# A change to a kernel

A Trainium2 kernel in raw Bass. Each change is traced through the code before it is run; then its result is given, and at the end why.

## The inputs

From the reference program:

~~~python
kernel_name = 'mk_decoder_postln_d2_seqx_r8_577a51'
~~~

The reference program's inputs, by name, type and shape:

~~~text
x: float32 [8, 256, 128]
ctx_1024: float32 [8, 512, 128]
L0_attn_ln_att_g: float32 [128]
L0_attn_ln_att_b: float32 [128]
L0_attn_ln_ffn_g: float32 [128]
L0_attn_ln_ffn_b: float32 [128]
L0_attn_att_time_decay: float32 [128]
L0_attn_att_time_first: float32 [128]
L0_attn_att_mix_k: float32 [128]
L0_attn_att_mix_v: float32 [128]
L0_attn_att_mix_r: float32 [128]
L0_attn_att_wk: float32 [128, 128]
L0_attn_att_wv: float32 [128, 128]
L0_attn_att_wr: float32 [128, 128]
L0_attn_att_wo: float32 [128, 128]
L0_attn_ffn_mix_k: float32 [128]
L0_attn_ffn_mix_r: float32 [128]
L0_attn_ffn_wk: float32 [128, 512]
L0_attn_ffn_wv: float32 [512, 128]
L0_attn_ffn_wr: float32 [128, 128]
L0_xattn_q_w: float32 [128, 128]
L0_xattn_k_w: float32 [128, 128]
L0_xattn_norm_w: float32 [128]
L0_xattn_gate_w: float32 [128, 128]
L0_xattn_gate_b: float32 [128]
L0_ffn_Wr: float32 [8, 128]
L0_ffn_W1: float32 [8, 128, 512]
L0_ffn_b1: float32 [8, 512]
L0_ffn_Wo: float32 [512, 128]
L0_ffn_bo: float32 [128]
L0_ffn_gamma: float32 [128]
L0_ffn_beta: float32 [128]
L1_attn_W_attn: float32 [128, 384]
L1_attn_b_attn: float32 [384]
L1_attn_W_proj: float32 [128, 128]
L1_attn_b_proj: float32 [128]
L1_xattn_Wq: float32 [1024, 128]
L1_xattn_bq: float32 [1024]
L1_xattn_Wk: float32 [1024, 128]
L1_xattn_bk: float32 [1024]
L1_xattn_Wv: float32 [1024, 128]
L1_xattn_bv: float32 [1024]
L1_xattn_Wo: float32 [128, 1024]
L1_ffn_Wr: float32 [128, 8]
L1_ffn_br: float32 [8]
L1_ffn_W1: float32 [8, 128, 512]
L1_ffn_b1: float32 [8, 512]
L1_ffn_W2: float32 [8, 512, 128]
L1_ffn_b2: float32 [8, 128]
~~~

## The kernel

This version passes the check below. Parts that the changes do not touch are left out, as marked.

~~~python
from contextlib import ExitStack
import concourse.bass as bass
from concourse import mybir
F32 = mybir.dt.float32
BF16 = mybir.dt.bfloat16
U32 = mybir.dt.uint32
ALU = mybir.AluOpType
ACT = mybir.ActivationFunctionType
AX = mybir.AxisListType
P = 128
D = 128
BATCH, SEQ, CTX = 8, 256, 512
GROUP = 2
ITERS = BATCH // GROUP
TOK = GROUP * SEQ
TT = TOK // P
# ... lines 17 to 22 left out
NH, HD = 16, 8
CB = 8
STRIPS, QUAD = 4, 4
# ... lines 26 to 31 left out
SLOTS = E * CAP
SB = (SLOTS + P - 1) // P
MASKED = -1.0e30
# ... lines 35 to 48 stand in the diff
V_ORDER = ((5, 0), (5, 1), (6, 0), (6, 1), (7, 0), (7, 1), (0, 0), (0, 1),
           (1, 0), (1, 1), (4, 0), (4, 1), (3, 0), (2, 1), (2, 0), (3, 1))
def decoder_kernel(
# ... lines 52 to 54 left out
    q_w, k_w, norm_w, gate_w, gate_b,
    m0_wr, m0_w1, m0_b1, m0_wo, m0_bo, m0_gamma, m0_beta,
    a1_w, a1_b, a1_wp, a1_bp,
    x1_wq, x1_bq, x1_wk, x1_bk, x1_wv, x1_bv, x1_wo,
    m1_wr, m1_br, m1_w1, m1_b1, m1_w2, m1_b2,
    out,
):
    with ExitStack() as stack:
        def sb(name, shape, dt=F32):
            return stack.enter_context(nc.sbuf_tensor(name, shape, dt))
        def semaphore(name):
            return stack.enter_context(nc.semaphore(name))
# ... lines 67 to 79 left out
        wattn = sb("wattn", [P, 3 * D])
        wproj = sb("wproj", [P, D])
        xwT = sb("xwT", [P, 4, PAIRS, D])
        wr1 = sb("wr1", [P, E])
        w1b = sb("w1b", [P, E, LIN])
        w2b = sb("w2b", [P, E, HT, D])
        col_rows = sb("col_rows", [N_COL, D])
        cols = sb("cols", [P, N_COL])
        decay_w = sb("decay_w", [P, 1])
        decay_e = sb("decay_e", [P, 1])
# ... lines 90 to 99 stand in the diff
        before = sb("before", [P, P], BF16)
        ones_bf = sb("ones_bf", [P, P], BF16)
        ones = sb("ones", [1, P])
        pick = sb("pick", [E, E, P], BF16)
        head_mask = sb("head_mask", [P, NH])
        quad_mask = sb("quad_mask", [P, QUAD])
# ... lines 106 to 143 left out
        XT = sb("XT", [P, TOK])
# ... lines 145 to 175 left out
        qT, kT = sb("qT", [P, TOK]), sb("kT", [P, TOK])
        V = sb("V", [P, TT, D])
# ... lines 178 to 180 left out
        km = [km_both[:, i * QUAD * P:(i + 1) * QUAD * P] for i in range(2)]
# ... lines 182 to 189 left out
        XTg = ctx_rest[:, 0:GROUP * P].rearrange("p (b h c) -> p b h c", b=GROUP, c=CB)
        Vg = ctx_rest[:, 0:GROUP * P].rearrange("p (b d) -> p b d", b=GROUP)
        Vgb = ctx_rest[:, GROUP * P:2 * GROUP * P].rearrange("p (b h d) -> p b h d", b=GROUP, d=HD)
# ... lines 193 to 204 left out
        KV_HOMES = {
            0: (as_row(X0), qpT[:, :], as_row(nTok), as_row(alpha)),
            1: tuple(big2[:, i, :] for i in range(HT)),
            2: (as_row(rf), qT[:, :], kT[:, :], as_row(V)),
# ... lines 209 to 236 left out
        zk, zv, zr = by_seq(qT[:, :]), by_seq(kT[:, :]), by_seq(qpT[:, :])
        dT, kS, vS = by_seq(flat(O)), by_seq(nT[:, :]), by_seq(flat(V))
# ... lines 239 to 241 left out
        ps = stack.enter_context(nc.psum_tensor("ps", [P, 8, 512], F32))
# ... lines 243 to 246 left out
        def tiles(i):
            return ps[:, i, :].rearrange("p (t d) -> p t d", t=TT)
# ... lines 249 to 257 left out
        b1_loaded, b1_split, b1_placed = semaphore("b1_loaded"), semaphore("b1_split"), semaphore("b1_placed")
        consts_ready = semaphore("consts_ready")
# ... lines 260 to 265 stand in the diff
        var_ready, rstd_ready = semaphore("var_ready"), semaphore("rstd_ready")
        p_ready, tnum_ready = semaphore("p_ready"), semaphore("tnum_ready")
# ... lines 268 to 292 left out
        qkv_ps, qk_ready, v_ready = semaphore("qkv_ps"), semaphore("qk_ready"), semaphore("v_ready")
        km_first, km_ready = semaphore("km_first"), semaphore("km_ready")
# ... lines 295 to 297 left out
        xg_ready, g_arg, g_exp = (semaphore(n) for n in ("xg_ready", "g_arg", "g_exp"))
# ... lines 299 to 324 left out
            (xw_raw[:, 2, :, :], half(x1_wv, D)),
            (xw_raw[:, 3, :, :], x1_wo.rearrange("p (j f) -> p j f", f=P)),
# ... lines 327 to 333 stand in the diff
        for row, v in ((R_LNG, ln_att_g), (R_LNB, ln_att_b), (R_FLNG, ln_ffn_g), (R_FLNB, ln_ffn_b),
                       (R_DECAY, time_decay), (R_FIRST, time_first), (R_MK, mix_k), (R_MV, mix_v),
                       (R_MR, mix_r), (R_FMK, ffn_mix_k), (R_FMR, ffn_mix_r), (R_NORMW, norm_w)):
            first_rows.append((col_rows[row:row + 1, :], one_row(v)))
# ... lines 338 to 344 stand in the diff
            (col_rows[R_B2:R_B2 + E, :], m1_b2),
# ... lines 346 to 352 stand in the diff
            return cols[:, i:i + 1]
        weight_turns = [([col_rows[0:N_FIRST, :]], cols[:, 0:N_FIRST]), ([col_rows[:, :]], cols[:, N_FIRST:N_COL])]
# ... lines 355 to 360 left out
        broadcast_rows = [(rows[0:1, lo:min(lo + 512, N_ROW)], row_bc[:, lo:min(lo + 512, N_ROW)])
# ... lines 362 to 378 left out
        def _(sp):
            def load_x(it):
                sp.dma_start(X0[:, :, :], at(x_v, it)).then_inc(x_loaded, 16)
            def load_ctx(it):
                sp.dma_start(ctx[:, :, :], at(ctx_v, it)).then_inc(ctx_loaded, 16)
            def store(it):
                sp.wait_ge(out_ready, it * GROUP + GROUP)
                sp.dma_start(at(out_v, it), Y[:, :, :]).then_inc(out_stored, 16)
            load_x(0)
            for dst, src in mix_loads:
                sp.dma_start(dst, src).then_inc(mix_loaded, 16)
            for dst, src in rec_loads:
                sp.dma_start(dst, src).then_inc(rec_loaded, 16)
            for dst, src in loads:
# ... lines 393 to 398 stand in the diff
            sp.dma_start(b1_parts[E:2 * E, :], b1_mid[:, :]).then_inc(b1_placed, 16)
            sp.dma_start(b1_parts[2 * E:3 * E, :], b1_low[:, :]).then_inc(b1_placed, 16)
            with sp.Fori(0, ITERS - 1) as it:
                sp.wait_ge(o_ps, it * (PAIRS * GROUP) + GROUP)
                load_x(it + 1)
                sp.wait_ge(o_ps, it * (PAIRS * GROUP) + 4 * GROUP)
                load_ctx(it + 1)
                store(it)
            for seq in range(GROUP):
                r = slice(seq * QT, (seq + 1) * QT)
                sp.wait_ge(out_ready, (ITERS - 1) * GROUP + seq + 1)
                sp.dma_start(at(out_v, ITERS - 1)[:, r, :], Y[:, r, :]).then_inc(out_stored, 16)
            sp.wait_ge(out_stored, 16 * (ITERS + 1) + 1)
        @block.tensor
        def _(pe):
            def keep_awake(b, count):
                for _ in range(count):
                    pe.transpose(ps[:, b, 2 * P:3 * P], ident[:, :], ident[:, :])
# ... lines 417 to 424 left out
            def turn_x(it, n, between=0):
                for seq in range(GROUP):
                    if seq:
                        keep_awake(6, between)
# ... lines 429 to 432 left out
            def token_major(b, lhs, w):
                for t in range(TT):
                    last = pe.matmul(ps[:, b, t * D:(t + 1) * D], lhs[:, t * P:(t + 1) * P], w, start=True, stop=True)
                return last
            def token_major_seq(b, lhs, w, seq):
                for t in range(seq * QT, (seq + 1) * QT):
                    last = pe.matmul(ps[:, b, t * D:(t + 1) * D], lhs[:, t * P:(t + 1) * P], w, start=True, stop=True)
                return last
            def set_up(n):
# ... lines 442 to 445 left out
                if step < N_TURNS:
                    for g, src in enumerate(weight_turns[step][0]):
# ... lines 448 to 461 left out
            keep_awake(5, 20)
# ... lines 463 to 482 left out
            def rec_attend(n):
                pe.wait_ge(wkv_ready, n + 1)
                token_major(4, rec[:, :, :].rearrange("p b s -> p (b s)"), wo[:, :]).then_inc(att_ps, 1)
# ... lines 486 to 492 left out
            def rec_gate(n):
                pe.wait_ge(mix_ready, n * 3 + 3)
                pe.wait_ge(kf_relu, n * HT + 2)
                token_major(7, zr[:, :, :].rearrange("p b s -> p (b s)"), fwr[:, :]).then_inc(rf_ps, 1)
# ... lines 497 to 524 left out
            def first_recurrent(n):
# ... lines 526 to 533 left out
                keep_awake(5, 26)
# ... lines 535 to 541 left out
                pe.wait_ge(ctxT_ready, n * 2 + 1)
                project_k(5, 0, 0)
                first_turn(2)
# ... lines 545 to 555 stand in the diff
                project_k(6, 1, 0)
                pe.wait_ge(rf_ready, it + 1)
# ... lines 558 to 614 left out
                token_major(7, XT, gwT[:, :]).then_inc(gate_ps, 1)
# ... lines 616 to 632 left out
            def mixture_top1(it):
# ... lines 634 to 638 left out
                for t in range(TT):
                    if t == QT:
                        turned_x_read(it, 2, 1)
                    last = pe.matmul(ps[:, 1, t * E:(t + 1) * E], XT[:, t * P:(t + 1) * P], wr0T[:, :],
# ... lines 643 to 699 left out
            def project_q(it, j, b):
                pe.matmul(bank(b), xwT[:, 0, j, :], XT[:, :], start=True, stop=True).then_inc(q_ps, 1)
# ... lines 702 to 714 left out
            def sparse_attention(it):
# ... lines 716 to 719 left out
                turned_x_read(it, 3, 0)
                pe.matmul(ps[:, 1, 0:SEQ], wattn[:, 0:D], XT[:, 0:SEQ], start=True, stop=True)
                turned_x_read(it, 3, 1)
# ... lines 723 to 734 stand in the diff
                        t = b * QT + 1
                        last = pe.matmul(ps[:, 4, b * P:(b + 1) * P], qT[:, t * P:(t + 1) * P], far_keys[:, b, :],
                                         start=True, stop=True)
                    last.then_inc(far_ps, 1)
                def mask_scores(u):
                    if u >= 2:
                        pe.wait_ge(s_arg, it * UNITS + u - 1)
                    for s in (2 * (u % 2), 2 * (u % 2) + 1):
                        pe.matmul(bank(s), ident_bf[:, :], causal[:, :].unsqueeze(1).to_broadcast([P, QUAD, P]),
                                  start=True, stop=False)
                def scores(u):
                    n = u // 2
                    t = SP_ORDER[n]
                    if n == 0:
                        pe.wait_ge(km_first, it + 1)
                    else:
                        pe.wait_ge(km_ready, it * (TT - 1) + n)
                    for s in (2 * (u % 2), 2 * (u % 2) + 1):
                        r = slice(s * SW, (s + 1) * SW)
                        last = pe.matmul(bank(s), qT[r, t * P:(t + 1) * P],
                                         km[n % 2][r, :], start=False, stop=True)
                    last.then_inc(s_ps, 1)
# ... lines 757 to 771 left out
                    pe.transpose(far_turn(n), G[:, b, :], ident[:, :]).then_inc(gT_ps, 1)
                def values_bank_read(n):
# ... lines 774 to 780 stand in the diff
                    pe.wait_ge(sT_ready, it * UNITS + 2 * n + 2)
                    if n == 0:
# ... lines 783 to 799 left out
                def project(seq):
                    pe.wait_ge(oT_ready, it * TT + (seq + 1) * QT)
# ... lines 802 to 816 stand in the diff
                masked_scores(4)
                values(0)
                turn_probs(2)
                masked_scores(5)
                turn_probs(3)
                turn_far(1)
                masked_scores(6)
                turn_probs(4)
                masked_scores(7)
# ... lines 826 to 840 left out
            def cross_attention(it, more_groups=True):
                turn_x(it, 4)
                def scores(j, t):
                    if t == 0:
                        pe.wait_ge(q_ready, it * PAIRS + j + 1)
                    for h in range(2):
                        r = slice(h * DK, (h + 1) * DK)
                        pe.matmul(bank(2 * (t % 2) + h), QTs[r, j % 2, t * P:(t + 1) * P], keys_of(j, t // QT)[r, :],
                                  start=True, stop=True).then_inc(c_ps, 1)
# ... lines 850 to 1081 left out
        def _(act):
            def copy(dst, src):
                return act.activation(dst, src, ACT.Copy)
            def set_up(n):
# ... lines 1086 to 1090 left out
                else:
                    srcs, dst = weight_turns[step]
                    src = tiles(b) if len(srcs) == 4 else ps[:, b, (N_FIRST if step == 1 else 0):srcs[0].shape[0]]
                copy(dst, src).then_inc(wT_sb, 1)
# ... lines 1095 to 1098 left out
            act.activation(decay_e[:, :], col(R_DECAY), ACT.Exp).then_inc(cols_ready, 1)
            def x_turned(it, n):
                for seq in range(GROUP):
                    act.wait_ge(xT_ps, (it * LAYERS + n - 1) * GROUP + seq + 1)
                    r = slice(seq * SEQ, (seq + 1) * SEQ)
                    copy(XT[:, r], ps[:, XT_BANKS[n - 1][seq], r]).then_inc(xT_ready, 1)
            def ctx_turned(n, b):
                for g in range(2):
                    act.wait_ge(ctxT_ps, n * 2 + g + 1)
                    copy(ctxT[:, g * 512:(g + 1) * 512], bank(b + g)).then_inc(ctxT_ready, 1)
            def rec_turned(n, k, b, scale, shift):
                act.wait_ge(hT_ps, n * 2 + k)
                act.activation(hT[:, :, 1:SEQ + 1], seqs(b), ACT.Identity, bias=col(shift), scale=col(scale))\
                    .then_inc(hT_ready, 1)
            def rec_projected(n, i, b):
                act.wait_ge(kvr_ps, n * 3 + i + 1)
                copy((kS, vS)[i][:, :, :], seqs(b)).then_inc(kvr_ready, 1)
            def rec_exp(n, i):
                act.wait_ge(wkv_arg, n * 4 + i + 1)
                if i in (0, 3):
                    shift = decay_w[:, 0:1] if i == 0 else col(R_FIRST)
                    act.activation(ex[i][:, :, :], ex[i][:, :, :], ACT.Exp, bias=shift).then_inc(wkv_exp, 1)
                else:
                    act.activation(ex[i][:, :, :], ex[i][:, :, :], ACT.Exp).then_inc(wkv_exp, 1)
# ... lines 1123 to 1128 left out
            def rec_gated(n):
                act.wait_ge(rf_ps, n + 1)
                act.activation(rf[:, :, :], tiles(7), ACT.Sigmoid).then_inc(rf_ready, 1)
            def first_turned(k, scale, shift):
                for seq, turned, done in ((0, half_turned, half_ready), (1, hT_ps, hT_ready)):
                    act.wait_ge(turned, k)
                    act.activation(hT[:, seq, 1:SEQ + 1], ps[:, 5 - seq, seq * SEQ:(seq + 1) * SEQ], ACT.Identity,
                                   bias=col(shift), scale=col(scale)).then_inc(done, 1)
            def first_key(seq):
                return copy(kS[:, seq, :], ps[:, 6 + seq, seq * SEQ:(seq + 1) * SEQ])
            def first_recurrent(n):
# ... lines 1140 to 1152 left out
                copy(xbv_wide, cols[:, R_XBV:R_XBV + PAIRS].unsqueeze(2).to_broadcast([P, PAIRS, P])).then_inc(cols_ready, 1)
                for i in range(2, N_SETUP):
                    set_up(i)
                ctx_turned(n, 2)
                first_turned(2, R_FLNG, R_FLNB)
# ... lines 1158 to 1163 stand in the diff
                context_values(n, 5, 3, 1)
            def keys(it, j, b, seq):
                act.wait_ge(k_ps, it * (2 * PAIRS) + K_ORDER.index((j, seq)) + 1)
                act.activation(keys_of(j, seq), bank(b), ACT.Identity, bias=col(R_BK + j)).then_inc(k_ready, 1)
            def context_values(it, j, b, seq):
                act.wait_ge(vx_ps, it * (2 * PAIRS) + V_ORDER.index((j, seq)) + 1)
                copy(values_of(j, seq), tiles(b)).then_inc(vx_ready, 1)
            def memory(it):
                act.activation(decay_e[:, :], col(R_DECAY), ACT.Exp)
# ... lines 1173 to 1179 left out
                act.activation(OT[:, :], bank(0), ACT.Identity, scale=col(R_NORMW)).then_inc(xw_ready, 1)
                keys(it, 6, 1, 0)
                copy(XT[:, :], bank(0)).then_inc(xT_ready, GROUP)
                act.wait_ge(qp_ps, it + 1)
                copy(qpT[:, :], bank(3)).then_inc(qp_ready, 1)
                act.wait_ge(nT_ps, it + 1)
                act.activation(nT[:, :], bank(1), ACT.Identity, scale=col(R_NORMW)).then_inc(nT_ready, 1)
                keys(it, 6, 5, 1)
                context_values(it, 6, 7, 0)
                def exps(t):
                    n = CTX + (t % QT + 1) * P
                    act.wait_ge(lg_max, it * TT + t + 1)
                    lo = 2 * (t % 2) * 512
                    act.activation(prob[:, t % 2, 0:n], psf[:, lo:lo + n], ACT.Exp, bias=nmax[:, t:t + 1],
                                   scale=lg_scale[:, t:t + 1], accum_out=rsum[:, 0, t:t + 1]).then_inc(lg_exp, 1)
                exps(0)
                context_values(it, 6, 6, 1)
                for t in range(TT - 1):
                    n = CTX + (t % QT + 1) * P
                    act.wait_ge(pT_ps, it * TT + t + 1)
                    copy(probT[:, 0, 0:n], psf[:, 4 * 512:4 * 512 + n]).then_inc(pT_ready, 1)
                    if t == 0:
                        exps(1)
                    if t + 2 < TT:
                        exps(t + 2)
# ... lines 1205 to 1212 left out
            def mixture_top1(it):
# ... lines 1214 to 1218 left out
                copy(ohT[:, :], ps[0:PARTS * E, 2, :]).then_inc(ohT_ready, 1)
                keys(it, 2, 7, 0)
                keys(it, 3, 1, 0)
                for h, b in enumerate((5, 6, 7, 0)):
# ... lines 1223 to 1232 left out
            def sparse_attention(it):
                act.wait_ge(cols_ready, 6)
                x_turned(it, 3)
                context_values(it, 3, 6, 0)
                act.wait_ge(qkv_ps, it * 4 + 1)
# ... lines 1238 to 1244 stand in the diff
                def turned(u):
                    act.wait_ge(sT_ps, it * UNITS + u + 1)
                    if u in (3, 4):
# ... lines 1248 to 1252 left out
                    copy(sp_turned[u], ps[:, 4:6, :].rearrange("p b n -> p (b n)")).then_inc(sT_ready, 1)
                def far_exps(b):
                    act.wait_ge(g_arg, it * GROUP + b + 1)
                    act.activation(G[:, b, :], G[:, b, :], ACT.Exp).then_inc(g_exp, 1)
# ... lines 1257 to 1267 stand in the diff
                far_exps(0)
                turned(2)
                exps(4)
                turned(3)
                far_turned(0)
                exps(5)
# ... lines 1274 to 1276 left out
                exps(6)
                exps(7)
# ... lines 1279 to 1282 left out
            def cross_attention(it, more_groups=True):
# ... lines 1284 to 1287 left out
                def exps(j, t, h):
                    s = 2 * t + h
                    act.wait_ge(c_max, it * (NS * PAIRS) + j * NS + s + 1)
                    act.activation(cprob[:, 2 * (t % 2) + h, :], bank(2 * (t % 2) + h), ACT.Exp, bias=nmax[:, s:s + 1],
                                   accum_out=rsum[:, j % 2, s:s + 1]).then_inc(c_exp, 1)
                def keep_context(j, seq):
                    act.wait_ge(o_ps, it * (PAIRS * GROUP) + j * GROUP + seq + 1)
                    r = slice(seq * SEQ, (seq + 1) * SEQ)
                    copy(CTs[:, j % 2, r], ps[:, 6, r]).then_inc(context_ready, 1)
                def pair(j):
                    for t in range(TT):
                        nj, nt = (j, t + 1) if t + 1 < TT else (j + 1, 0)
                        first = t == 0 and j == 0
                        if t % 2 == 0:
                            exps(nj, nt, 0)
                            if not first:
                                exps(nj, nt, 1)
                        act.wait_ge(cT_ps, it * (NS * PAIRS) + j * NS + 2 * t + 2)
                        copy(cprobT[:, 2 * (t % 2) + 1, :], bank(5)).then_inc(cT_odd, 1)
                        if first:
                            exps(nj, nt, 1)
# ... lines 1309 to 1312 left out
                        if t % 2 and nj < PAIRS:
                            for h in range(2):
                                exps(nj, nt, h)
# ... lines 1316 to 1331 left out
                exps(0, 0, 0)
                exps(0, 0, 1)
# ... lines 1334 to 1336 left out
            def mixture_top2(it, more=True):
# ... lines 1338 to 1342 left out
                act.activation(ex1[:, :, :], ex1[:, :, :], ACT.Exp).then_inc(e1_exp, 1)
# ... lines 1344 to 1347 left out
                for b in range(GROUP):
                    act.wait_ge(xb_ps, it * GROUP + b + 1)
                    copy(xb[:, b, :], ps[:, 3 + b, 0:SLOTS]).then_inc(xb_ready, 1)
# ... lines 1351 to 1366 left out
                for e in range(E):
# ... lines 1368 to 1370 left out
                    act.activation(yT[:, :, e * CAP:(e + 1) * CAP],
                                   ps[:, 2 + e % 2, 0:W].rearrange("p (b c) -> p b c", b=GROUP),
                                   ACT.Identity, bias=col(R_B2 + e)).then_inc(y_ready, 1)
# ... lines 1374 to 1399 left out
        def _(pool):
# ... lines 1401 to 1434 left out
            def head_constants():
# ... lines 1436 to 1441 left out
                for s in range(2, STRIPS):
                    pool.drain()
                    pool.tensor_tensor(quad_mask[:, :], quad_mask[:, :], strips[:, s, :], ALU.add)
# ... lines 1445 to 1461 left out
            def rec_value_mix():
                for z, r in ((zv, R_MV), (zr, R_MR)):
                    pool.tensor_tensor(z[:, :, :], dT[:, :, :], col(r).unsqueeze(2).to_broadcast([P, GROUP, SEQ]), ALU.mult)
                    pool.drain()
                    pool.tensor_tensor(z[:, :, :], z[:, :, :], hT[:, :, 0:SEQ], ALU.add).then_inc(vr_mix_ready, 1)
# ... lines 1467 to 1478 left out
            def rec_weighted_values(n):
                pool.wait_ge(wkv_exp, n * 4 + 2)
                pool.tensor_tensor(b2v[:, :, :], ex[1][:, :, :], vS[:, :, :], ALU.mult).then_inc(b2v_ready, 1)
            def rec_own_values(n):
                pool.wait_ge(wkv_exp, n * 4 + 4)
                pool.tensor_tensor(bv_[:, :, :], ex[3][:, :, :], vS[:, :, :], ALU.mult)
            def rec_numerator(n):
                pool.wait_ge(p_ready, n + 1)
                pool.tensor_tensor(t_num[:, :, :], ex[2][:, :, :], p_num[:, :, 0:SEQ], ALU.mult)
                pool.drain()
                pool.tensor_tensor(t_num[:, :, :], t_num[:, :, :], bv_[:, :, :], ALU.add)
            def rec_numerator_gated(n):
                pool.drain()
                pool.wait_ge(kvr_ready, n * 3 + 3)
                pool.tensor_tensor(t_num[:, :, :], t_num[:, :, :], rS[:, :, :], ALU.mult).then_inc(tnum_ready, 1)
# ... lines 1494 to 1504 left out
            def group(it, more=True):
                for seq in range(GROUP):
                    pool.wait_ge(ssq_ready, it * GROUP + seq + 1)
                    r = slice(seq * QT, (seq + 1) * QT)
                    pool.tensor_tensor(ssq_eps[:, r], ssq[:, r], eps_rms[:, r], ALU.add)
# ... lines 1510 to 1514 left out
                for t in range(TT):
                    last = pool.tensor_tensor(nTok[:, t, :], NHAT[:, t, :], normw_bc[:, :], ALU.mult)
# ... lines 1517 to 1523 left out
                def keys_of_tile(n):
                    t = SP_ORDER[n]
                    pool.tensor_tensor(km[n % 2].rearrange("p (i k) -> p i k", i=QUAD),
# ... lines 1527 to 1533 stand in the diff
                                              kT[:, k0:k0 + CB].unsqueeze(1).to_broadcast([P, NH, CB]),
# ... lines 1535 to 1541 stand in the diff
                                              quad_heads[:, i:i + 1, :].unsqueeze(3).to_broadcast([P, TT, NH, HD]),
                                              ALU.mult)
                last.then_inc(vq_ready, 1)
                pool.wait_ge(s_ps, it * UNITS + 2)
                keys_of_tile(2)
                pool.tensor_tensor(NHAT[:, :, :], X[:, :, :], bproj_bc[:, :].unsqueeze(1).to_broadcast([P, TT, D]),
                                   ALU.add).then_inc(base_ready, 1)
# ... lines 1549 to 1573 left out
            rec_numerator_gated(0)
            head_constants()
# ... lines 1576 to 1582 stand in the diff
        def _(dve):
            def tiles_of(seq):
                return range(seq * QT, (seq + 1) * QT)
# ... lines 1586 to 1594 left out
            def normalised(src, dst, seq):
                for t in tiles_of(seq):
                    last = dve.tensor_scalar(dst[:, t, :], src[:, t, :], mv[:, t, 0:1], rstd[:, t:t + 1],
                                             ALU.subtract, ALU.mult)
# ... lines 1599 to 1615 left out
            def token_shift(z, r, done):
                for b in range(GROUP):
                    last = dve.scalar_tensor_tensor(out=z[:, b, :], in0=dT[:, b, :], scalar=col(r),
                                                    in1=hT[:, b, 0:SEQ], op0=ALU.mult, op1=ALU.add)
# ... lines 1620 to 1636 left out
            def rec_running_max(n):
                dve.wait_ge(kvr_ready, n * 3 + 1)
                for b in range(GROUP):
                    last = dve.tensor_tensor_scan(o_max[:, b, 1:SEQ + 1], w_bc[:, :], kS[:, b, :], -1e38, ALU.add, ALU.max)
                last.then_inc(o_max_ready, 1)
            def rec_first_max():
                for b in range(GROUP):
                    last = dve.scalar_tensor_tensor(out=o_new[:, b, :], in0=kS[:, b, :], scalar=col(R_FIRST),
                                                    in1=o_max[:, b, 0:SEQ], op0=ALU.add, op1=ALU.max)
                last.then_inc(o_new_ready, 1)
            def rec_key_sum(n):
                dve.wait_ge(wkv_exp, n * 4 + 2)
                for b in range(GROUP):
                    dve.tensor_tensor_scan(q_den[:, b, 1:SEQ + 1], ex[0][:, b, :], ex[1][:, b, :], 0.0, ALU.mult, ALU.add)
            def rec_value_sum(n):
                dve.wait_ge(b2v_ready, n + 1)
                for b in range(GROUP):
                    last = dve.tensor_tensor_scan(p_num[:, b, 1:SEQ + 1], ex[0][:, b, :], b2v[:, b, :], 0.0,
                                                  ALU.mult, ALU.add)
                last.then_inc(p_ready, 1)
            def rec_denominator(n):
                dve.drain()
                dve.wait_ge(wkv_exp, n * 4 + 4)
                dve.tensor_tensor(t_den[:, :, :], ex[2][:, :, :], q_den[:, :, 0:SEQ], ALU.mult)
                dve.drain()
                dve.tensor_tensor(t_den[:, :, :], t_den[:, :, :], ex[3][:, :, :], ALU.add)
# ... lines 1663 to 1665 left out
            def rec_wkv(n):
                dve.drain()
                dve.wait_ge(tnum_ready, n + 1)
                dve.tensor_tensor(rec[:, :, :], rec[:, :, :], t_num[:, :, :], ALU.mult).then_inc(wkv_ready, 1)
# ... lines 1670 to 1681 left out
            def rec_feed(n, last_use_of_x=None):
                for h in range(HT):
                    dve.wait_ge(kf_relu, n * HT + h + 1)
                    dve.tensor_tensor(big2[:, h, :], big[:, h, :], big[:, h, :], ALU.mult).then_inc(kf_ready, 1)
# ... lines 1686 to 1704 left out
            def first_columns():
# ... lines 1706 to 1708 left out
                dve.tensor_scalar(decay_w[:, :], decay_e[:, :], -1.0, None, ALU.mult).then_inc(cols_ready, 1)
                mixed_weights(1, R_MV, vr_mix_ready)
                dve.tensor_scalar(w_bc[:, :], w_bc[:, :], decay_w[:, 0:1], None, ALU.add).then_inc(cols_ready, 1)
# ... lines 1712 to 1718 left out
            def first_recurrent(n):
# ... lines 1720 to 1732 left out
                dve.tensor_tensor(b2v[:, :, :], ex[1][:, :, :], vS[:, :, :], ALU.mult).then_inc(b2v_ready, 1)
# ... lines 1734 to 1745 left out
            def memory(it):
# ... lines 1747 to 1756 left out
                for t in range(TT):
# ... lines 1758 to 1763 left out
                    if t == 1:
                        dve.wait_ge(gate_ps, it + 1)
                        dve.tensor_tensor(alpha[:, :, :], tiles(7), gate_bc[:, :].unsqueeze(1).to_broadcast([P, TT, D]),
                                          ALU.add).then_inc(gate_sum, 1)
# ... lines 1768 to 1771 left out
                def gated(seq):
# ... lines 1773 to 1784 left out
                    dve.tensor_tensor(y, y, half_of(alpha, seq), ALU.mult)
                    dve.drain()
                    dve.scalar_tensor_tensor(out=y, in0=half_of(X, seq), scalar=2.0, in1=y, op0=ALU.mult, op1=ALU.add)
                    dve.drain()
                layer_norm(it, 1, gated, Y, X, layer_done)
            def mixture_top1(it):
# ... lines 1791 to 1801 left out
                dve.tensor_tensor(onehot[:, :, :], iota_e[:, :].unsqueeze(1).to_broadcast([P, TT, PARTS * E]),
                                  topf[:, :, 0:1].to_broadcast([P, TT, PARTS * E]), ALU.is_equal).then_inc(onehot_ready, 1)
                dve.wait_ge(xT_ready, (it * LAYERS + 2) * GROUP)
                for e in range(E):
                    dve.wait_ge(pick_ps, it * E + e + 1)
                    dve.tensor_tensor(XE[:, e % 2, :], XT[:, :], bank(3 + e % 2), ALU.mult).then_inc(xe_ready, 1)
                for t in range(TT):
                    dve.tensor_tensor(NHAT[:, t, :], X[:, t, :], bo_bc[:, :], ALU.add)
                    dve.tensor_tensor(X1[:, t, :], X[:, t, :], beta_bc[:, :], ALU.add)
                dve.memset(bn_eps, 1e-12 * D)
                dve.drain()
                for seq in range(GROUP):
                    dve.wait_ge(moe_ps, it * GROUP + seq + 1)
                    dve.tensor_tensor(half_of(Y, seq), half_of(NHAT, seq), half_of(tiles(1 + seq), seq), ALU.add)
# ... lines 1816 to 1818 left out
                    for t in tiles_of(seq):
                        dve.scalar_tensor_tensor(out=Y[:, t, :], in0=Y[:, t, :], scalar=mv[:, t, 0:1],
                                                 in1=gamma_bc[:, :], op0=ALU.subtract, op1=ALU.mult)
                dve.memset(bn_eps, 1e-5 * D)
                dve.drain()
                def post_normalised(seq):
                    dve.wait_ge(rstd_ready, it * (LNS * GROUP) + GROUP + seq + 1)
                    for t in tiles_of(seq):
                        dve.scalar_tensor_tensor(out=Y[:, t, :], in0=Y[:, t, :], scalar=rstd[:, t:t + 1],
                                                 in1=X1[:, t, :], op0=ALU.mult, op1=ALU.add)
                    dve.drain()
                layer_norm(it, 3, post_normalised, Y, X, layer_done)
            def sparse_attention(it):
                def unit(u):
# ... lines 1833 to 1844 left out
                    dve.tensor_tensor(SP_[u % 2], scored, nm.unsqueeze(2).to_broadcast([P, 2 * QUAD, P]), ALU.add)\
                        .then_inc(s_arg, 1)
                def far(n):
                    b = SP_ORDER[n] // QT
                    by_key = "p (h c) -> p h c"
                    dve.tensor_tensor(G[:, b, :].rearrange(by_key, c=CB), far_scores[:, b, :].rearrange(by_key, c=CB),
                                      s_nmax[:, n, :].unsqueeze(2).to_broadcast([P, NH, CB]), ALU.add).then_inc(g_arg, 1)
                def divided(n):
# ... lines 1853 to 1855 left out
                    dve.reciprocal(kT[:, r], ps[:, o, P:2 * P])
                    dve.drain()
                    dve.tensor_tensor(qT[:, r], ps[:, o, 0:P], kT[:, r], ALU.mult).then_inc(oT_ready, 1)
                def add_attention(seq):
                    dve.wait_ge(proj_ps, it * GROUP + seq + 1)
                    dve.tensor_tensor(half_of(Y, seq), half_of(NHAT, seq), half_of(tiles(1 + seq), seq), ALU.add)
# ... lines 1862 to 1866 left out
                dve.wait_ge(xT_ready, (it * LAYERS + 3) * GROUP)
                for b in range(GROUP):
# ... lines 1869 to 1891 stand in the diff
                    if u % 2 and SP_ORDER[u // 2] % QT == 1:
                        far(u // 2)
# ... lines 1894 to 1901 left out
            def cross_attention(it, more_groups=True):
# ... lines 1903 to 1909 left out
                def add_products(j, h, tiles_, b):
                    for t in tiles_:
                        last = dve.scalar_tensor_tensor(out=X1[:, t, :], in0=ps[:, b, t * D:(t + 1) * D],
                                                        scalar=cross_inv[:, j % 2, 2 * t + h:2 * t + h + 1], in1=X1[:, t, :],
                                                        op0=ALU.mult, op1=ALU.add)
                    return last
                def add_early(j, h, b):
                    if h == 0:
                        dve.wait_ge(wo_ps, it * (PAIRS + 2) + j + 1)
                    for t in tiles_of(0):
                        o = (h * QT + t % QT) * D
                        dve.scalar_tensor_tensor(out=X1[:, t, :], in0=ps[:, b, o:o + D],
                                                 scalar=cross_inv[:, j % 2, 2 * t + h:2 * t + h + 1], in1=X1[:, t, :],
                                                 op0=ALU.mult, op1=ALU.add)
# ... lines 1924 to 2103 left out
~~~

## The check

Each version is built for the chip and then run in the instruction-level simulator with its race detector on. The run must end, and the outputs must be finite and agree with the reference within bounds. A version can fail by a data race, a semaphore race, a deadlock, NaN or inf, wrong values, a read of memory that it has not written, or a refusal by the build. The simulator fills memory that was never written with NaN and refuses most reads of bytes that still belong to an earlier tile. The race detector takes semaphore waits and drains, with what follows from them, as order. Queue order serves between TensorE's matmuls and transposes, except in the row-tile case below; on another engine it does not order a compute instruction's write after an earlier compute instruction's read, whatever the distance. It also counts as data races, when nothing orders them, two engines on one PSUM bank and 32-partition quadrant, reads included; two matmuls from different row tiles of one tiling mode into one bank and quadrant; and two Pool instructions in which different Q7 cores both read or both write the same 16 partitions, the cores being counted from each operand's start partition. A wait on an engine's compute instruction covers its earlier compute instructions. Most reads of SBUF or PSUM bytes last written under another tensor's name are refused, padding included.

## Change 1, to the kernel above

~~~diff
--- before.py
+++ after.py
@@ -35,14 +35,14 @@
 ARENA = 20 * TOK
 R_LNG, R_LNB, R_FLNG, R_FLNB, R_DECAY, R_FIRST, R_MK, R_MV, R_MR, R_FMK, R_FMR, R_NORMW = range(12)
 R_BATT = 12
-R_BQ = 14
+R_BQ = R_BATT + 3
 R_BK = R_BQ + PAIRS
 R_B1 = R_BK + PAIRS
 R_B2 = R_B1 + E * HT
 R_XBV = R_B2 + E
 N_COL = R_XBV + PAIRS
-V_GATEB, V_BV, V_BO, V_BPROJ, V_GAMMA, V_BETA, V_NORMW = range(7)
-V_BR = 7 * D
+V_GATEB, V_BO, V_BPROJ, V_GAMMA, V_BETA, V_NORMW = range(6)
+V_BR = 6 * D
 N_ROW = V_BR + E
 K_ORDER = ((5, 0), (5, 1), (6, 0), (6, 1), (7, 0), (7, 1), (0, 0), (0, 1), (2, 0), (3, 0),
            (1, 0), (1, 1), (4, 0), (4, 1), (2, 1), (3, 1))
@@ -90,10 +90,12 @@
         bq_scaled = sb("bq_scaled", [P, PAIRS])
         battq_scaled = sb("battq_scaled", [P, 1])
         row_bc = sb("row_bc", [P, N_ROW])
-        gate_bc, bv_bc, bo_bc, bproj_bc, gamma_bc, beta_bc, normw_bc = (
-            row_bc[:, i * D:(i + 1) * D] for i in (V_GATEB, V_BV, V_BO, V_BPROJ, V_GAMMA, V_BETA, V_NORMW))
+        gate_bc, bo_bc, bproj_bc, gamma_bc, beta_bc, normw_bc = (
+            row_bc[:, i * D:(i + 1) * D] for i in (V_GATEB, V_BO, V_BPROJ, V_GAMMA, V_BETA, V_NORMW))
         br_bc = row_bc[:, V_BR:V_BR + E]
         xbv_out = sb("xbv_out", [P, D])
+        abv_wide = sb("abv_wide", [P, P])
+        abv_out = abv_wide
         ident = sb("ident", [P, P])
         ident_bf = sb("ident_bf", [P, P], BF16)
         causal = sb("causal", [P, P], BF16)
@@ -260,6 +262,8 @@
         wT_ps = semaphore("wT_ps")
         wT_sb = semaphore("wT_sb")
         cols_ready = semaphore("cols_ready")
+        abv_ready, abv_ps, abv_read = semaphore("abv_ready"), semaphore("abv_ps"), semaphore("abv_read")
+        wproj_loaded = semaphore("wproj_loaded")
         x_loaded, ctx_loaded, out_stored = (semaphore(n) for n in ("x_loaded", "ctx_loaded", "out_stored"))
         RNS, LNS = 3, 6
         rvar_ready, rrstd_ready = semaphore("rvar_ready"), semaphore("rrstd_ready")
@@ -327,7 +331,7 @@
         ]
         layer_loads = [
             (w1a[:, :, :], m0_w1.rearrange("e c h -> c e h")), (wo0[:, :, :], half(m0_wo, D)),
-            (wattn[:, :], a1_w), (wproj[:, :], a1_wp), (wr1[:, :], m1_wr),
+            (wattn[:, :], a1_w), (wr1[:, :], m1_wr),
             (w1b[:, :, :], m1_w1.rearrange("e c h -> c e h")),
         ] + [(w2b[:, e, :, :], half(m1_w2[e, :, :], D)) for e in range(E)]
         first_rows = []
@@ -338,7 +342,7 @@
         N_FIRST = len(first_rows)
         mix_loads = [(wk[:, :], att_wk), (wv[:, :], att_wv), (wr[:, :], att_wr)]
         rec_loads = [
-            (col_rows[R_BATT:R_BATT + 2, :], a1_b[0:2 * D].rearrange("(j p) -> j p", p=P)),
+            (col_rows[R_BATT:R_BATT + 3, :], a1_b[0:3 * D].rearrange("(j p) -> j p", p=P)),
             (col_rows[R_BQ:R_BQ + PAIRS, :], x1_bq.rearrange("(j p) -> j p", p=P)),
             (col_rows[R_BK:R_BK + PAIRS, :], x1_bk.rearrange("(j p) -> j p", p=P)),
             (col_rows[R_B1:R_B1 + E * HT, :], m1_b1.rearrange("e (h p) -> (e h) p", p=P)),
@@ -346,7 +350,7 @@
             (col_rows[R_XBV:R_XBV + PAIRS, :], x1_bv.rearrange("(j p) -> j p", p=P)),
             (wo[:, :], att_wo), (fwk[:, :], ffn_wk), (fwv[:, :, :], half(ffn_wv, D)), (fwr[:, :], ffn_wr),
         ]
-        for i, v in enumerate((gate_b, a1_b[2 * D:3 * D], m0_bo, a1_bp, m0_gamma, m0_beta, norm_w)):
+        for i, v in enumerate((gate_b, m0_bo, a1_bp, m0_gamma, m0_beta, norm_w)):
             loads.append((rows[0:1, i * D:(i + 1) * D], one_row(v)))
         loads.append((rows[0:1, V_BR:V_BR + E], one_row(m1_br)))
         def col(i):
@@ -393,6 +397,7 @@
                 sp.dma_start(dst, src).then_inc(weights_loaded, 16)
             load_ctx(0)
             sp.dma_start(b1_rest, m0_b1).then_inc(b1_loaded, 16)
+            sp.dma_start(wproj[:, :], a1_wp).then_inc(wproj_loaded, 16)
             for dst, src in layer_loads:
                 sp.dma_start(dst, src).then_inc(layers_loaded, 16)
             sp.wait_ge(b1_split, 1)
@@ -545,11 +550,15 @@
                 pe.wait_ge(ctxT_ready, n * 2 + 2)
                 project_k(5, 1, 1)
                 project_v(5, 2, 0)
+                pe.wait_ge(abv_ready, 1)
+                pe.wait_ge(wproj_loaded, 16)
+                pe.matmul(ps[:, 3, 0:D], abv_wide[:, :], wproj[:, :], start=True, stop=True).then_inc(abv_ps, 1)
                 for h in range(HT):
                     rec_widen(n, h)
                 rec_gate(n)
                 rec_narrow(n, 0)
                 rec_narrow(n, 1)
+                pe.wait_ge(abv_read, 1)
                 project_v(5, 3, 1)
                 pe.wait_ge(consts_ready, 1)
             def memory(it):
@@ -723,12 +732,14 @@
                 pe.matmul(ps[:, 1, SEQ:TOK], wattn[:, 0:D], XT[:, SEQ:TOK], start=True, stop=True).then_inc(qkv_ps, 1)
                 pe.matmul(bank(2), wattn[:, D:2 * D], XT[:, :], start=True, stop=True).then_inc(qkv_ps, 1)
                 values_read(it, 3, 0)
-                pe.wait_ge(xg_ready, it + 1)
-                for b in range(GROUP):
-                    last = pe.matmul(ps[:, 6, b * D:(b + 1) * D], XTg[:, b, :, :], wattn[:, 2 * D:3 * D],
-                                     start=True, stop=True)
-                last.then_inc(qkv_ps, 1)
-                token_major(7, XT, wattn[:, 2 * D:3 * D]).then_inc(qkv_ps, 1)
+                def own_values(seq):
+                    return token_major_seq(7, XT, wattn[:, 2 * D:3 * D], seq)
+                def far_values():
+                    pe.wait_ge(xg_ready, it + 1)
+                    for b in range(GROUP):
+                        last = pe.matmul(ps[:, 6, b * D:(b + 1) * D], XTg[:, b, :, :], wattn[:, 2 * D:3 * D],
+                                         start=True, stop=True)
+                    last.then_inc(qkv_ps, 1)
                 def far_scores_of():
                     pe.wait_ge(far_keys_ready, it + 1)
                     for b in range(GROUP):
@@ -774,7 +785,7 @@
                     if n >= 2:
                         pe.wait_ge(oT_ready, it * TT + n - 1)
                     else:
-                        pe.wait_ge(v_ready, it + 1)
+                        pe.wait_ge(v_ready, it * 2 + 2)
                 def values(n, parts=(0, P)):
                     t = SP_ORDER[n]
                     b, far, o = t // QT, t % QT == 1, 6 + n % 2
@@ -802,15 +813,19 @@
                     if seq == 0:
                         pe.wait_ge(s_arg, it * UNITS + UNITS - 1)
                     token_major_seq(1 + seq, qT, wproj[:, :], seq).then_inc(proj_ps, 1)
-                pe.wait_ge(qk_ready, it * 2 + 2)
                 def masked_scores(u):
                     mask_scores(u)
                     scores(u)
-                masked_scores(0)
+                pe.wait_ge(qk_ready, it * 2 + 1)
+                mask_scores(0)
+                own_values(0)
+                scores(0)
+                own_values(1).then_inc(qkv_ps, 1)
+                pe.wait_ge(qk_ready, it * 2 + 2)
                 masked_scores(1)
+                far_values()
                 far_scores_of()
                 masked_scores(2)
-                keep_awake(5, 5)
                 turn_probs(0)
                 masked_scores(3)
                 turn_probs(1)
@@ -1158,6 +1173,8 @@
                 for seq in range(GROUP):
                     keys(n, 5, seq, seq)
                 context_values(n, 5, 2, 0)
+                act.wait_ge(abv_ps, 1)
+                copy(abv_out[:, :], ps[:, 3, 0:D]).then_inc(abv_read, 1)
                 for h in range(HT):
                     rec_rectify(n, h)
                 rec_gated(n)
@@ -1238,7 +1255,11 @@
                 act.activation(qT[:, :], bank(1), ACT.Identity, bias=battq_scaled[:, 0:1], scale=float(HD) ** -0.5)\
                     .then_inc(qk_ready, 1)
                 act.wait_ge(qkv_ps, it * 4 + 2)
+                act.wait_ge(km_first, it + 1)
                 act.activation(kT[:, :], bank(2), ACT.Identity, bias=col(R_BATT + 1)).then_inc(qk_ready, 1)
+                act.activation(decay_e[:, :], col(R_DECAY), ACT.Exp)
+                act.wait_ge(qkv_ps, it * 4 + 3)
+                copy(V[:, :, :], tiles(7)).then_inc(v_ready, 1)
                 def exps(u):
                     act.wait_ge(s_arg, it * UNITS + u + 1)
                     act.activation(SP_[u % 2], SP_[u % 2], ACT.Exp).then_inc(s_exp, 1)
@@ -1257,11 +1278,14 @@
                 def far_turned(b):
                     act.wait_ge(gT_ps, it * GROUP + b + 1)
                     copy(GT[:, b, :], far_turn(SP_ORDER.index(b * QT + 1))).then_inc(gT_ready, 1)
+                exps(0)
                 act.wait_ge(far_ps, it + 1)
                 copy(far_scores, ps[:, 4, 0:GROUP * P].rearrange("p (b n) -> p b n", b=GROUP)).then_inc(far_ready, 1)
-                exps(0)
+                act.wait_ge(qkv_ps, it * 4 + 4)
+                copy(Vgb.rearrange("p b h d -> p b (h d)"), ps[:, 6, 0:GROUP * D].rearrange("p (b d) -> p b d", b=GROUP))\
+                    .then_inc(v_ready, 1)
+                exps(1)
                 turned(0)
-                exps(1)
                 turned(1)
                 exps(2)
                 exps(3)
@@ -1527,7 +1551,7 @@
                                        kT[:, t * P:(t + 1) * P].unsqueeze(1).to_broadcast([P, QUAD, P]),
                                        quad_mask[:, :].unsqueeze(2).to_broadcast([P, QUAD, P]), ALU.mult)\
                         .then_inc(km_ready, 1)
-                pool.wait_ge(km_first, it + 1)
+                pool.wait_ge(qk_ready, it * 2 + 2)
                 for b in range(GROUP):
                     k0 = b * SEQ + P - CB
                     last = pool.tensor_tensor(far_keys[:, b, :].rearrange("p (h c) -> p h c", c=CB),
@@ -1535,7 +1559,7 @@
                                               head_mask[:, :].unsqueeze(2).to_broadcast([P, NH, CB]), ALU.mult)
                 last.then_inc(far_keys_ready, 1)
                 keys_of_tile(1)
-                pool.wait_ge(v_ready, it + 1)
+                pool.wait_ge(v_ready, it * 2 + 1)
                 by_head = "p t (h d) -> p t h d"
                 for i in range(QUAD):
                     last = pool.tensor_tensor(VQ[i].rearrange(by_head, h=NH), V[:, :, :].rearrange(by_head, h=NH),
@@ -1576,7 +1600,11 @@
             expert_rows()
             rec_rstd(0, 2)
             pool.wait_ge(wT_sb, N_SETUP)
+            pool.tensor_copy(abv_wide[:, :], col(R_BATT + 2).to_broadcast([P, P])).then_inc(abv_ready, 1)
             rec_rstd(0, 3)
+            pool.wait_ge(abv_read, 1)
+            pool.tensor_tensor(bproj_bc[:, :], bproj_bc[:, :], abv_out[:, :], ALU.add)
+            pool.drain()
             for it in range(ITERS):
                 group(it, more=it < ITERS - 1)
         @block.vector
@@ -1869,23 +1897,20 @@
                     last = dve.tensor_copy(XTg[:, b, :, :], XT[:, b * SEQ + P - CB:b * SEQ + P].unsqueeze(1)
                                            .to_broadcast([P, NH, CB]))
                 last.then_inc(xg_ready, 1)
-                dve.wait_ge(qk_ready, it * 2 + 2)
+                dve.wait_ge(qkv_ps, it * 4 + 2)
                 t = SP_ORDER[0]
                 for i in range(QUAD):
-                    last = dve.tensor_scalar(km[0][:, i * P:(i + 1) * P], kT[:, t * P:(t + 1) * P], quad_mask[:, i:i + 1],
-                                             None, ALU.mult)
+                    last = dve.tensor_scalar(km[0][:, i * P:(i + 1) * P], ps[:, 2, t * P:(t + 1) * P],
+                                             col(R_BATT + 1), quad_mask[:, i:i + 1], ALU.add, ALU.mult)
                 last.then_inc(km_first, 1)
-                dve.wait_ge(qkv_ps, it * 4 + 4)
-                dve.tensor_tensor(V[:, :, :], tiles(7), bv_bc[:, :].unsqueeze(1).to_broadcast([P, TT, D]), ALU.add)
-                dve.tensor_tensor(Vgb.rearrange("p b h d -> p b (h d)"),
-                                  ps[:, 6, 0:GROUP * D].rearrange("p (b d) -> p b d", b=GROUP),
-                                  bv_bc[:, :].unsqueeze(1).to_broadcast([P, GROUP, D]), ALU.add).then_inc(v_ready, 1)
                 for u in range(UNITS):
                     unit(u)
-                    if u == 0:
+                    if u == 3:
+                        dve.wait_ge(v_ready, it * 2 + 2)
                         dve.tensor_tensor(Vg.rearrange("p b (h d) -> p b h d", h=NH), Vgb,
                                           head_mask[:, :].unsqueeze(2).unsqueeze(1).to_broadcast([P, GROUP, NH, HD]),
                                           ALU.mult)
+                    if u == 1:
                         dve.wait_ge(far_ready, it + 1)
                         dve.tensor_reduce(far_nmax[:, :, :], far_scores.rearrange("p b (h c) -> p b h c", c=CB), AX.X,
                                           ALU.max, negate=True)
~~~

### Trace

1. Hunks in order.
- Constants: `R_BQ` goes 14 to 15; the `V_BV` row is dropped, so `V_BR = 6 * D`.
- `row_bc` loses one view; new `abv_wide` [P, P], with `abv_out` the same tensor.
- New semaphores `abv_ready`, `abv_ps`, `abv_read`, `wproj_loaded`.
- `wproj` leaves `layer_loads` for its own DMA; the `a1_b` load takes 3 rows; `loads` has one row fewer.
- PE setup: matmul into `ps[:, 3, 0:D]`, and a wait before `project_v(5, 3, 1)`.
- PE sparse: own values (bank 7) and far values (bank 6) are split and moved; `v_ready` counts 2 per trip; `keep_awake(5, 5)` goes.
- ACT: copies abv; waits `km_first` before `kT`; dummy Exp; copies `V` and `Vgb`; `exps(0)` moves ahead of the far-score copy.
- Pool: waits change; it builds `abv_wide` and adds `abv_out` to `bproj_bc`.
- DVE: `km[0]` is taken from PSUM bank 2; the `Vg` product moves to u == 3 and `far_nmax` to u == 1.

2. Column table. Rows 12, 13, 14 are loaded by `a1_b[0:3 * D]`, and `R_BQ` starts at 15, so rows stay contiguous. `N_FIRST` counts the 12 first rows; the second turn fills `cols[:, N_FIRST:N_COL]`, which includes column 14. `rec_loads` keeps its number of DMAs. `loads` and `layer_loads` each lose one; their wait targets are in lines left out. Space: `abv_wide` adds 512 B per partition, `row_bc` loses 512 B and `cols` gains 4 B. No concern.

3. Algebra. Attention divides by the probability sum (`reciprocal(ps[:, o, P:2 * P])`), so a constant value bias passes through as bv @ wproj. `abv_wide[c, m] = bv[c]`; as lhsT with rhs `wproj[c, d]` it gives sum over c of bv[c]·wproj[c, d] in every output row m. Pool adds that to `bproj_bc`, which is later added to X. The values agree, and far values get the same treatment because `Vgb` also loses its bias.

4. Does Pool touch `cols` or `bproj_bc` before they are written? ACT ends each set-up step with `copy(dst, src).then_inc(wT_sb, 1)`, and Pool waits `wT_sb, N_SETUP`, so both tables are covered. `abv_wide` is written by Pool, read by PE after `abv_ready` 1, overwritten by ACT after `abv_ps` 1, and read by Pool after `abv_read` 1. `pool.drain()` follows the in-place add. Nothing reads the old bias row any more.

5. Can setup deadlock? PE waits `abv_ready` after `first_turn(2)` and `project_v(5, 2, 0)`. Pool gives it after `rec_rstd(0, 2)` and `wT_sb`. ACT's set-up copies come before `ctx_turned`, so `wT_sb` fills before `ctxT_ready`, which PE has already waited for. The second norm's rstd precedes the turn that PE has already made. `wproj_loaded` comes from an SP DMA issued with no new wait in front. Pool needs the third norm for `rec_rstd(0, 3)`, and that comes after the abv copy. No cycle appears.

6. Bank 3 in setup. ACT's `ctx_turned(n, 2)` read banks 2 and 3; PE waited `ctxT_ready` 2. ACT reads the product and gives `abv_read`; PE waits for it before `project_v(5, 3, 1)`. The banks of `rec_widen` and `rec_narrow` are in lines left out. `rec_gate` uses bank 7. No printed line puts another tensor in bank 3 here.

7. Sparse trip it = 0: q gives `qkv_ps` 1, k gives 2. DVE waits 2 and reads bank 2 into `km[0]` with (k + bias) * mask, using two fp32 pointer scalars and one PSUM input; that is legal. ACT waits `km_first` 1 before reading bank 2, so the two readers do not collide. `mask_scores(1)` writes banks 2 and 3 only after `qk_ready` 2, behind both readers. `mask_scores(0)` writes banks 0 and 1 after `qk_ready` 1, when ACT has left bank 1. At it = 3 the targets are 14, 7 and 4, and the order is the same.

8. `own_values(0)` runs between the mask and the scores but writes bank 7, so banks 0 and 1 keep their written-bits. `own_values(1)` gives `qkv_ps` 3 and `far_values` gives 4: four per trip. Bank 6 was freed by `values_read(it, 3, 0)`, whose ACT increment also follows earlier ACT reads of bank 7.

9. `v_ready`: ACT alone increments it, 1 after `V` and 2 after `Vgb`. Pool reads `V` at it*2 + 1. PE writes banks 6 and 7 in `values` after it*2 + 2. All three waits shown are rescaled. At it = 3, the values are 7 and 8.

10. `XTg` shares `ctx_rest[:, 0:256]` with `Vg`. Can DVE overwrite `XTg` before `far_values` reads it? DVE waits `v_ready` 2, which follows ACT's wait on `qkv_ps` 4, which follows those matmuls. `Vgb` sits at 256:512, disjoint.

11. Is `Vg` ready when PE reads it? `far_turned(0)` comes after `exps(3)`, and `turn_far(1)` shows the tile with n = 1 to be a far tile. `far(1)` runs at u = 3, after the `Vg` product in the same trip of the loop, so its `g_arg` stands behind `Vg`. The chain `g_arg`, `g_exp`, `gT_ps`, `gT_ready` leads to PE. Tile n = 0 is near, so `far_nmax` after unit 1 still precedes unit 2.

12. Waiting cycle in the loop? DVE after unit 1 waits `far_ready`. ACT's `exps(0)` needs only unit 0, and `far_ps` needs PE through `masked_scores(1)`, `far_values` and Pool's `far_keys`. Pool needs `qk_ready` 2. PE does not need unit 1 before `far_scores_of`. It runs through.

13. Bank 4: `far_scores_of` fills it and ACT copies it out; then `turn_probs(0)` writes banks 4 and 5. Formerly the far copy preceded `exps(0)`, so `s_exp` 1 covered it. Now `exps(0)` comes first, so `s_exp` alone would no longer cover the read. PE would need `far_ready` or a later ACT increment. The body of `turn_probs` is left out, so this stays open. No printed line shows the transpose going ahead without a wait on `far_ready`.

14. Other rewritten orders. Pool's `qk_ready` 2 covers `kT` and, through ACT, `km_first`. The dummy Exp rewrites `decay_e`, as `memory` does, and its start-up reader on DVE is long past. The dropped `keep_awake` carried no increment.

15. The printed lines give complete chains for the new values, bias and bank-2 sharing. The riskiest new access shown is the paired read of bank 2, closed by `act.wait_ge(km_first, it + 1)`. The residual risk is the bank-4 reuse of step 13, a PSUM race if the unseen helper leans on `s_exp`. The forecast is a pass, held with moderate confidence.

Verdict before the run: it passes the check (chance of passing: 62 in 100).

### Result

The version passed the check.

## Why change 1 passed

A near version failed with a data race:

~~~text
PsumBankConflict: PSUM bank conflict (core 0): Activation READ(ps) and the earlier DVE READ(ps) both use PSUM bank 2, partitions 0-31, and nothing orders them: the earlier instruction is DVE instruction #189 and engine Activation is only synchronized with DVE instructions through #183.
[cut]
~~~

From that version to this one:

~~~diff
--- before.py
+++ after.py
@@ -1256,4 +1256,5 @@
                     .then_inc(qk_ready, 1)
                 act.wait_ge(qkv_ps, it * 4 + 2)
+                act.wait_ge(km_first, it + 1)
                 act.activation(kT[:, :], bank(2), ACT.Identity, bias=col(R_BATT + 1)).then_inc(qk_ready, 1)
                 act.activation(decay_e[:, :], col(R_DECAY), ACT.Exp)
@@ -1551,5 +1552,5 @@
                                        quad_mask[:, :].unsqueeze(2).to_broadcast([P, QUAD, P]), ALU.mult)\
                         .then_inc(km_ready, 1)
-                pool.wait_ge(km_first, it + 1)
+                pool.wait_ge(qk_ready, it * 2 + 2)
                 for b in range(GROUP):
                     k0 = b * SEQ + P - CB
~~~

The weakest place is PSUM bank 2. DVE now builds `km[0]` from `ps[:, 2, t * P:(t + 1) * P]` after `dve.wait_ge(qkv_ps, it * 4 + 2)`, and ACT copies `bank(2)` into `kT` after the same count. Before the change DVE read `kT` in SBUF behind `qk_ready`, so only ACT read the bank. Now `act.wait_ge(km_first, it + 1)` puts ACT's read after the last of DVE's four.

The near version lacks that wait. Its message names an ACT READ and an earlier DVE READ of bank 2 with nothing ordering them, ACT being synchronized only through DVE #183 and the DVE read being #189. The check states that two engines on one bank and quadrant race, reads included. The Trainium skill's PSUM page measures the same ScalarE-read with VectorE-read collision on trn2, with wrong data, so the wait matters on a chip too.

The near version also left Pool on `km_first`. That increment once implied `kT` was written, because DVE read `kT` first; with DVE reading PSUM it no longer does. `pool.wait_ge(qk_ready, it * 2 + 2)` restores the order for `far_keys`. The message does not name this second gap, and no run shows it alone.

The trace in hindsight. The forecast was right. Step 7 decided it: both readers of bank 2 start from `qkv_ps` 2, and `km_first` orders them. Step 14 closed Pool's read of `kT`.

Step 9 is false in "All three waits shown are rescaled": DVE's wait on `v_ready`, `it * 2 + 2`, is new, so two are rescaled and one added.

Step 13 rested on the left-out body of `turn_probs`; the pass settles the bank-4 doubt in the simulator. Steps 4, 5, 6 and 8 lean on left-out lines too: the set-up steps, the norms, the banks of the feed helpers and `values_read`.

To carry over. When a second engine starts reading a PSUM bank directly instead of its SBUF copy, check that the two readers are ordered, and recheck each wait that used the old reader's semaphore as proof that the copy was written.
